# A change to a kernel

A Trainium2 kernel in raw Bass. Each change is traced through the code before it is run; then its result is given, and at the end why.

## The inputs

From the reference program:

~~~python
kernel_name = 'mk_decoder_preln_d2_seqx_r8_105e98'
~~~

The reference program's inputs, by name, type and shape:

~~~text
x: float32 [16, 128, 256]
ctx_1024: float32 [16, 128, 128]
mask_BxS2_bf1: bool [16, 128]
L0_attn_Wqkv: float32 [768, 256]
L0_attn_Wout: float32 [256, 256]
L0_xattn_Wq: float32 [256, 2048]
L0_xattn_Wk: float32 [128, 2048]
L0_xattn_Wv: float32 [128, 2048]
L0_xattn_Wo: float32 [2048, 256]
L0_xattn_gq: float32 [128]
L0_xattn_gk: float32 [128]
L0_ffn_router_weight: float32 [8, 256]
L0_ffn_sh_gate: float32 [1024, 256]
L0_ffn_sh_up: float32 [1024, 256]
L0_ffn_sh_down: float32 [256, 1024]
L0_ffn_r_gate: float32 [128, 256]
L0_ffn_r_up: float32 [128, 256]
L0_ffn_r_down: float32 [256, 128]
L1_attn_Wq: float32 [256, 256]
L1_attn_bq: float32 [256]
L1_attn_Wk: float32 [256, 64]
L1_attn_bk: float32 [64]
L1_attn_Wv: float32 [256, 64]
L1_attn_bv: float32 [64]
L1_attn_Wo: float32 [256, 256]
L1_attn_bo: float32 [256]
L1_xattn_Wq: float32 [256, 2048]
L1_xattn_Wk: float32 [128, 1024]
L1_xattn_Wv: float32 [128, 1024]
L1_xattn_Wo: float32 [2048, 256]
L1_ffn_gate_w: float32 [1024, 256]
L1_ffn_up_w: float32 [1024, 256]
L1_ffn_down_w: float32 [256, 1024]
~~~

## The kernel

This version passes the check below. Parts that the changes do not touch are left out, as marked.

~~~python
import numpy as np
import concourse.bass as bass
from concourse import mybir
from contextlib import ExitStack
F32 = mybir.dt.float32
BF16 = mybir.dt.bfloat16
F32R = mybir.dt.float32r
I32 = mybir.dt.int32
HIGH_BITS = -(1 << 12)
ALU = mybir.AluOpType
ACT = mybir.ActivationFunctionType
AX = mybir.AxisListType
P = 128
BATCHES = 16
PARTS = ((0, 0), (0, 1), (1, 0))
EMBED = 256
# ... lines 17 to 19 left out
def nonneg(count):
    return max(count, 0) if isinstance(count, int) else count
class Chain:
    def __init__(self, engine, sem, per):
        self.engine, self.sem, self.per = engine, sem, per
# ... lines 25 to 42 left out
class Core:
    def __init__(self, nc, ctx):
        self.nc, self.ctx = nc, ctx
        self.x = ctx.enter_context(nc.sbuf_tensor("x", [P, BATCHES * EMBED], F32))
        self.mean = ctx.enter_context(nc.sbuf_tensor("mean", [P, BATCHES], F32))
        self.variance = ctx.enter_context(nc.sbuf_tensor("variance", [P, BATCHES], F32))
        self.rstd = ctx.enter_context(nc.sbuf_tensor("rstd", [P, BATCHES], F32))
        self.minus_half = ctx.enter_context(nc.sbuf_tensor("minus_half", [P, BATCHES], F32))
        self.ident = ctx.enter_context(nc.sbuf_tensor("ident", [P, P], F32))
        self.ident_bf = ctx.enter_context(nc.sbuf_tensor("ident_bf", [P, P], BF16))
        self.minus_ident_bf = ctx.enter_context(nc.sbuf_tensor("minus_ident_bf", [P, P], BF16))
        self.ones_bf = ctx.enter_context(nc.sbuf_tensor("ones_bf", [P, P], BF16))
        self.ones = ctx.enter_context(nc.sbuf_tensor("ones", [P, P], F32))
        self.gains = ctx.enter_context(nc.sbuf_tensor("gains", [P, 2], F32))
        self.least_scale = ctx.enter_context(nc.sbuf_tensor("least_scale", [P, 1], F32))
        self.grouped_columns = ctx.enter_context(nc.sbuf_tensor("grouped_columns", [P, 3 * EC + 8], F32))
        self.grouped_row = ctx.enter_context(nc.sbuf_tensor("grouped_row", [1, EMBED], F32))
        self.mask = ctx.enter_context(nc.sbuf_tensor("mask", [P, BATCHES], mybir.dt.uint8))
        self.constants_loaded = ctx.enter_context(nc.semaphore("constants_loaded"))
        self.region = [ctx.enter_context(nc.sbuf_tensor("weights_even", [P, 10240], F32)), None]
        self.banks = [ctx.enter_context(nc.psum_tensor(f"bank{n}", [P, 512], F32)) for n in range(8)]
        self.semaphores = [[ctx.enter_context(nc.semaphore(f"layer_{parity}_{k}")) for k in range(SEMAPHORES)]
                           for parity in ("even", "odd")]
        self.x_loaded = [ctx.enter_context(nc.semaphore(f"x_loaded_{c}")) for c in range(4)]
        self.weights_loaded = [ctx.enter_context(nc.semaphore(f"weights_loaded_{n}")) for n in range(6)]
# ... lines 68 to 71 left out
class Layer:
    def __init__(self, core, n, name, ctx):
        self.parity, self.used = n % 2, 0
        self.core, self.nc, self.name, self.ctx = core, core.nc, name, ctx
        self.h = self.sbuf("h", [P, EMBED], F32)
        self.hT = self.sbuf("hT", [P, EC, P], F32)
        self.stats = self.sbuf("stats", [P, 6], F32)
        self.passed = self.sbuf("passed", [P, 1], F32)
        self.mean_var = self.sbuf("mean_var", [P, 2], F32)
        self.h_ready = self.sem("h_ready")
        self.hT_filled = self.sem("hT_filled")
        self.hT_ready = self.sem("hT_ready")
        self.y_filled = self.sem("y_filled")
        self.x_updated = self.sem("x_updated")
        self.tail_chain = self.sem("tail_chain")
    def sbuf(self, name, shape, dtype=F32):
        return self.ctx.enter_context(self.nc.sbuf_tensor(f"{self.name}_{name}", shape, dtype))
    def sem(self, name):
        self.used += 1
        return self.core.semaphores[self.parity][self.used - 1]
    def clear_last_layers_semaphores(self, sp):
        last = [s.num for s in self.core.semaphores[1 - self.parity]]
# ... lines 94 to 127 left out
class Statistics:
    def __init__(self, layer, name, batches):
        self.core, self.batches = layer.core, batches
        self.stats = layer.sbuf(f"{name}_stats", [P, batches, 6])
        self.mean_var = layer.sbuf(f"{name}_mean_var", [P, batches, 2])
        self.stats_ready, self.mean_var_ready = layer.sem(f"{name}_stats_ready"), layer.sem(f"{name}_mean_var_ready")
        self.variance_ready, self.rstd_ready = layer.sem(f"{name}_variance_ready"), layer.sem(f"{name}_rstd_ready")
    def dve(self, dve, first, k=1):
        core, columns = self.core, slice(first, first + self.batches)
# ... lines 137 to 147 left out
    def pool_rstd(self, pool, first, k=1):
        core, columns = self.core, slice(first, first + self.batches)
# ... lines 150 to 154 left out
def setup(nc, core, x_dram, ident_dram, weights, dram):
    with ExitStack() as ctx:
        layer = Layer(core, 1, "setup", ctx)
# ... lines 158 to 162 left out
        def _(sp):
# ... lines 164 to 175 left out
        def _(pool):
# ... lines 177 to 183 left out
        def _(act):
# ... lines 185 to 188 left out
        def _(dve):
            dve.wait_ge(core.x_loaded[0], 16)
            stats.dve(dve, 0)
def load_weights(sp, core, n, dram, places=None, parts=2):
    columns = dram.shape[1]
# ... lines 194 to 203 left out
def batch_there(b):
    return not isinstance(b, int) or 0 <= b < BATCHES
def causal_attention(nc, core, dram, weights, next_weights, high_weights, low_weights):
# ... lines 207 to 209 left out
    SCALE = float(D) ** -0.5
# ... lines 211 to 214 left out
    with ExitStack() as ctx:
        layer = Layer(core, n, "causal", ctx)
        sem, sbuf = layer.sem, layer.sbuf
        region = core.region[n]
        at = 0
        def place(columns, pattern=None, **sizes):
# ... lines 221 to 246 left out
        SLICE = SPLIT_COLUMNS // BATCHES
# ... lines 248 to 280 left out
        def _(sp):
# ... lines 282 to 285 left out
        def _(pool):
# ... lines 287 to 305 left out
            def split_weights(b, s):
# ... lines 307 to 311 left out
                pool.tensor_tensor(slice_of(high_weights, b), part, slice_of(low_weights, b).bitcast(F32),
                                   ALU.subtract).then_inc(weights_split, 1)
# ... lines 314 to 326 left out
        def _(act):
# ... lines 328 to 332 left out
            def copy_headsT(b):
                act.wait_ge(headsT_filled, b + 1)
                act.wait_ge(layer.y_filled, nonneg(b))
# ... lines 336 to 365 left out
            def copy_values(b, s):
                act.wait_ge(constants_ready, 2)
                act.wait_ge(v_filled, b + 1)
                act.wait_ge(layer.y_filled, nonneg(b - 2))
# ... lines 370 to 403 left out
        def _(dve):
# ... lines 405 to 440 left out
            def update_x(b):
                dve.wait_ge(layer.y_filled, b + 1)
# ... lines 443 to 483 left out
        def _(pe):
# ... lines 485 to 549 left out
            def project_heads(b):
# ... lines 551 to 554 left out
                last.then_inc(layer.y_filled, 1)
# ... lines 556 to 602 left out
                    scores(t + 1, 1 - s, 1)
                    scores_transposed(t + 1, 1 - s, 0)
            batches(pe, step)
BLOCK = 32
FP8_MAX, LEAST_SCALE = 448.0, 1e-30
LEAST_NORMAL = 2.0 ** -6
# ... lines 609 to 619 stand in the diff
                                    core.least_scale[:, 0:1].to_broadcast([P, scratch.blocks]), ALU.mult, ALU.max)
def dve_scale(dve, core, source, scratch, step, done):
    step(dve.tensor_reduce(scratch.largest[:, :], source.rearrange("p (b k) -> p b k", k=BLOCK), AX.X,
                           ALU.max, apply_absolute_value=True))
    step(dve_block_scale(dve, core, scratch))
    step(dve.reciprocal(scratch.inverse[:, :], scratch.scale[:, :]))
    step(dve.tensor_tensor(scratch.scaled[:, :].rearrange("p (b k) -> p b k", k=BLOCK),
                           source.rearrange("p (b k) -> p b k", k=BLOCK),
                           scratch.inverse[:, :].unsqueeze(2).to_broadcast([P, scratch.blocks, BLOCK]), ALU.mult))
    step(dve.tensor_scalar(scratch.rounder[:, :].bitcast(I32), scratch.scaled[:, :].bitcast(I32), EXPONENT_BITS, None,
                           ALU.bitwise_and))
    dve.tensor_scalar(scratch.rounder[:, :], scratch.rounder[:, :], LEAST_NORMAL, ROUNDER, ALU.max, ALU.mult)\
       .then_inc(done, 1)
def pool_round(pool, scratch, out, step, done):
# ... lines 634 to 657 left out
def normed_cross_attention(nc, core, dram, next_weights, high_weights, low_weights):
# ... lines 659 to 663 left out
    with ExitStack() as ctx:
        layer = Layer(core, n, "cross1", ctx)
        sem, sbuf = layer.sem, layer.sbuf
# ... lines 667 to 678 left out
        high = [sbuf(f"high{s}", [P, EC + 1, P], F32R) for s in range(2)]
        low = [sbuf(f"low{s}", [P, EC + 1, P], F32R) for s in range(2)]
# ... lines 681 to 688 left out
        bank_q, bank_k, bank_qT, bank_kT, bank_scores, bank_probsT, bank_out, bank_y = core.banks
# ... lines 690 to 714 left out
        def _(sp):
# ... lines 716 to 728 left out
        def _(pool):
# ... lines 730 to 752 left out
            def low_context(b, s):
                pool.wait_ge(context_high, b + 1)
                pool.tensor_tensor(context_halves[s][1][:, :], context[s][:, :],
                                   context_halves[s][0][:, :].bitcast(F32), ALU.subtract).then_inc(context_low, 1)
# ... lines 757 to 773 left out
        def _(act):
# ... lines 775 to 791 left out
            def exponentials(i, x):
# ... lines 793 to 795 left out
                for j in range(PER):
                    last = act.activation(probs[x][:, j, :], bank_scores[:, j * P:(j + 1) * P], ACT.Exp,
                                          scale=q_rms[x][:, j:j + 1], bias=shift[x][:, j:j + 1],
# ... lines 799 to 804 left out
            def square_k(i):
                act.wait_ge(k_filled, i + 1)
                act.wait_ge(k_summed, nonneg(i))
                act.activation(k_squares, four(bank_k), ACT.Square, scale=float(D) ** -0.5).then_inc(k_squared, 1)
# ... lines 809 to 812 left out
            def copy_kT(i, x):
                act.wait_ge(kT_filled, i + 1)
                act.wait_ge(scores_filled, nonneg(i - 1))
                act.activation(kT[x], four(bank_kT), ACT.Copy, scale=gain[:, 0:1]).then_inc(kT_ready, 1)
# ... lines 817 to 847 left out
        def _(dve):
            def fused_lows(k):
                dve.wait_ge(fused_high, k + 1)
                dve.tensor_tensor(fused_weights(k, 1), fused_banks[k][:, :], fused_weights(k, 0).bitcast(F32),
                                  ALU.subtract).then_inc(fused_low, 1)
# ... lines 853 to 874 left out
            def make_low_heads(i, x):
                dve.wait_ge(heads_high, i + 1)
                dve.tensor_tensor(heads[x][1][:, :, :], four(bank_out), heads[x][0][:, :, :].bitcast(F32),
                                  ALU.subtract).then_inc(heads_low, 1)
# ... lines 879 to 890 left out
            def make_low(b, s):
                dve.wait_ge(high_ready, b + 1)
                dve.tensor_tensor(low[s][:, :, :], bank_kT[:, 0:EMBED + P].rearrange("p (c t) -> p c t", t=P),
                                  high[s][:, :, :].bitcast(F32), ALU.subtract).then_inc(halves_ready, 1)
# ... lines 895 to 940 left out
        def _(pe):
# ... lines 942 to 961 left out
            def add_halves(out, s, chunks, first_column, g):
                jobs = [(c, a, b) for c in chunks for a, b in PARTS]
                for k, (c, a, b) in enumerate(jobs):
                    at = first_column + c % EC * HEADS * D + g * PER * D
                    half = (high, low)[a][s]
# ... lines 967 to 1017 left out
            def add_output(i, x, b, s, g):
# ... lines 1019 to 1021 left out
                jobs = [(g * PER + j, j, a, c) for j in range(PER) for a, c in PARTS]
# ... lines 1023 to 1059 left out
INTER = 1024
GATE_UP_JOBS, TURNED_EARLY = 2 * EC * INTER // 512, 4
def gate_up_job(k):
    return k % (2 * EC) // EC, k % EC, k // (2 * EC)
def job_source(weights, k, i):
    w, c, half = gate_up_job(k)
    at = w * EC * INTER + (4 * half + i) * EMBED + c * P
    return weights[:, at:at + P]
def job_target(split, k):
    w, c, half = gate_up_job(k)
    at = w * EC * INTER + c * INTER + half * 512
    return split[:, at:at + 512]
def masked_cross_attention(nc, core, dram, next_weights, quantised_h, split):
# ... lines 1073 to 1075 left out
    BOTH = 2
# ... lines 1077 to 1079 left out
    SCALE = float(D) ** -0.5
# ... lines 1081 to 1083 left out
    with ExitStack() as ctx:
        layer = Layer(core, n, "cross4", ctx)
        sem, sbuf = layer.sem, layer.sbuf
# ... lines 1087 to 1117 left out
        SLICE = 3 * EC * 1024 // BATCHES
        scratch = [Scratch(layer, f"weights{k}", SLICE) for k in range(2)]
# ... lines 1120 to 1123 left out
        scratch_h = Scratch(layer, "h", BOTH * EMBED, (h_scaled_at, h_rounder_at))
# ... lines 1125 to 1132 left out
        bank_probsT, bank_out, bank_y = core.banks[4], core.banks[5], core.banks[6:8]
# ... lines 1134 to 1167 left out
        def _(sp):
# ... lines 1169 to 1186 left out
        def _(pool):
# ... lines 1188 to 1197 left out
            def round_h(q, part):
# ... lines 1199 to 1207 left out
                else:
                    pool.wait_ge(h_round_chain, base + 2)
                    pool.tensor_tensor(quantised_h[:, bass.ds(q * BOTH * EMBED, BOTH * EMBED)]
# ... lines 1211 to 1213 left out
                                       .to_broadcast([P, scratch_h.blocks, BLOCK]), ALU.mult).then_inc(h_rounded, 1)
            def low_context(p, s):
                pool.wait_ge(context_high, p + 1)
                pool.tensor_tensor(context_split[s][1][:, :, :], context[s][:, :, :],
                                   context_split[s][0][:, :, :].bitcast(F32), ALU.subtract).then_inc(context_low, 1)
# ... lines 1219 to 1240 left out
        def _(act):
            def normalise_h(b):
                act.wait_ge(h_shift_ready, 2 if b >= LEFT_BY_ONE else 1)
                act.wait_ge(layer.hT_filled, nonneg(b))
                act.activation(layer.h[:, :], core.batch_x(b), ACT.Identity, bias=core.column(h_shift, b),
                               scale=core.column(core.rstd, b)).then_inc(layer.h_ready, 1)
# ... lines 1247 to 1254 left out
            for k in range(FUSED):
                act.wait_ge(fused_filled, k + 1)
                act.activation(fused_weights(k, 0), core.banks[FUSED_BANKS[k]][:, :], ACT.Copy).then_inc(fused_high, 1)
# ... lines 1258 to 1266 left out
            def exponentials(i, x):
# ... lines 1268 to 1270 left out
                for j in range(JOBS):
                    last = act.activation(probs[x][:, j, :], bank_scores[x][:, j * P:(j + 1) * P], ACT.Exp,
                                          scale=SCALE, bias=shift[x][:, j:j + 1], accum_out=sums[x][:, j:j + 1])
# ... lines 1274 to 1295 left out
            def normalise(q):
                act.wait_ge(normed_shift_ready, q + 1)
                act.wait_ge(h_scaled, nonneg(q))
                for k in range(BOTH):
                    last = act.activation(normed[:, k * EMBED:(k + 1) * EMBED], core.batch_x(BOTH * q + k),
                                          ACT.Identity, bias=normed_shift[:, k:k + 1],
                                          scale=core.column(core.rstd, BOTH * q + k))
                last.then_inc(normed_ready, 1)
            def copy_late_weights(jobs):
                act.wait_ge(q_filled, GROUPS * PAIRS)
                for k in jobs:
                    act.wait_ge(turned_filled, k + 1)
                    act.activation(job_target(split[0], k), core.banks[k][:, :], ACT.Copy).then_inc(turned_high, 1)
# ... lines 1309 to 1336 left out
        def _(dve):
# ... lines 1338 to 1363 left out
            def inverse_h(q):
                dve.wait_ge(h_scale_chain, H_STEPS * q + 1)
                dve_block_scale(dve, core, scratch_h).then_inc(h_scale_chain, 1)
                dve.wait_ge(h_scale_chain, H_STEPS * q + 2)
                dve.reciprocal(scratch_h.inverse[:, :], scratch_h.scale[:, :]).then_inc(h_scale_chain, 1)
# ... lines 1369 to 1382 left out
            def make_low_hT(b, s, k):
                dve.wait_ge(high_ready, b + 1)
                dve.tensor_tensor(hT[s][1][:, :, k, :], bank_h[:, 0:EMBED].rearrange("p (c t) -> p c t", c=EC),
                                  hT[s][0][:, :, k, :].bitcast(F32), ALU.subtract).then_inc(low_ready, 1)
            for k in range(FUSED):
                dve.wait_ge(fused_high, k + 1)
                dve.tensor_tensor(fused_weights(k, 1), core.banks[FUSED_BANKS[k]][:, :],
                                  fused_weights(k, 0).bitcast(F32), ALU.subtract).then_inc(fused_low, 1)
                if k in TURNED_AFTER:
                    make_low_hT(TURNED_AFTER.index(k), 0, TURNED_AFTER.index(k))
            def make_low_heads(i, x):
                dve.wait_ge(heads_high, i + 1)
                dve.tensor_tensor(heads[x][1][:, :, :], four(bank_out), heads[x][0][:, :, :].bitcast(F32),
                                  ALU.subtract).then_inc(heads_low, 1)
# ... lines 1397 to 1476 left out
        def _(pe):
# ... lines 1478 to 1508 left out
            def project_q(i, p, s, g):
# ... lines 1510 to 1514 left out
                jobs = [(c, a, b) for c in range(EC) for a, b in PARTS]
# ... lines 1516 to 1543 left out
            def weigh_context(i, p, s, g):
# ... lines 1545 to 1548 left out
                jobs = [(k, a, b) for a, b in ((0, 0), (1, 0), (0, 1)) for k in range(BOTH)]
# ... lines 1550 to 1556 left out
            def add_output(i, x, p, s, g):
# ... lines 1558 to 1560 left out
                jobs = [(k, j, a, b) for k in range(BOTH) for j in range(PER) for a, b in PARTS]
# ... lines 1562 to 1566 left out
            def turn_late_weights(jobs):
                pe.wait_ge(slice_rounded, -(-2 * EC * INTER // SLICE))
# ... lines 1569 to 1599 left out
def gated_mlp(nc, core, dram, next_weights):
    n = 2
    INTER, EXPERTS = 1024, 8
    TILES = INTER // P + 1
    QUAD = 4
# ... lines 1605 to 1610 left out
    with ExitStack() as ctx:
        layer = Layer(core, n, "mlp", ctx)
        sem, sbuf = layer.sem, layer.sbuf
# ... lines 1614 to 1622 left out
        inner = [sbuf(f"inner{s}", [P, QUAD * P]) for s in range(2)]
# ... lines 1624 to 1627 left out
        gap, ratio, both, share, weight_half = (sbuf(f"router{k}", [P, QUAD]) for k in range(5))
        bank_h, bank_y = core.banks[0:2], core.banks[6:8]
        bank_gate, bank_up = [core.banks[2], core.banks[4]], [core.banks[3], core.banks[5]]
# ... lines 1631 to 1653 left out
        def _(sp):
# ... lines 1655 to 1657 left out
        def _(pool):
            def low_inner(i):
                pool.wait_ge(inner_high, i + 1)
                pool.wait_ge(tile_down, downs(i - 2))
                pool.tensor_tensor(halves[i % 2][1][:, :], inner[i % 2][:, :],
                                   halves[i % 2][0][:, :].bitcast(F32), ALU.subtract).then_inc(inner_low, 1)
# ... lines 1664 to 1677 left out
        def _(act):
# ... lines 1679 to 1684 left out
            def high_h(q):
                for c in range(EC):
                    act.wait_ge(layer.hT_filled, EC * q + c + 1)
                    act.wait_ge(tile_filled, TILES * q)
                    act.activation(hT[0][:, c, :], bank_h[c][:, :], ACT.Copy).then_inc(high_ready, 1)
            def tanh_of_gate(i):
                act.wait_ge(tile_filled, i + 1)
                act.wait_ge(gated_ready, nonneg(i - 1))
                act.activation(tanh[i % 2][:, :], bank_gate[i % 2][:, :], ACT.Tanh, scale=0.5).then_inc(tanh_ready, 1)
            def high_inner(i):
# ... lines 1695 to 1697 left out
                act.activation(halves[i % 2][0][:, :], inner[i % 2][:, :], ACT.Copy).then_inc(inner_high, 1)
# ... lines 1699 to 1723 left out
        def _(dve):
            share_step = Chain(dve, share_chain, 3)
            tail_step = Chain(dve, layer.tail_chain, STATISTICS_STEPS)
            def low_weights(k):
                dve.wait_ge(weights_high, k + 1)
                dve.tensor_tensor(of_tile(split_weights[1], k), of_tile(region, k),
                                  of_tile(split_weights[0], k).bitcast(F32), ALU.subtract).then_inc(weights_low, 1)
            def normalise(q, j):
# ... lines 1732 to 1735 left out
                dve.tensor_scalar(h[:, j, :], core.batch_x(b), core.column(core.mean, b), core.column(core.rstd, b),
                                  ALU.subtract, ALU.mult).then_inc(layer.h_ready, 1)
# ... lines 1738 to 1770 left out
            def add_routed(q):
                dve.wait_ge(tile_down, downs(TILES * q))
# ... lines 1773 to 1830 left out
        def _(pe):
# ... lines 1832 to 1839 left out
            def route_strips(q):
# ... lines 1841 to 1844 left out
                jobs = [(half, c) for half in range(2) for c in range(EC)]
# ... lines 1846 to 1857 left out
            def gate_and_up(i, k):
# ... lines 1859 to 1861 left out
                jobs = [(c, a, b) for c in range(EC) for a, b in PARTS]
# ... lines 1863 to 1903 left out
def grouped_attention(nc, core, dram, next_weights):
# ... lines 1905 to 1910 left out
    SCALE = float(D) ** -0.5
    VW = 2 * D
    TILE = 2 * VW
    with ExitStack() as ctx:
        layer = Layer(core, n, "grouped", ctx)
        sem, sbuf = layer.sem, layer.sbuf
# ... lines 1917 to 1920 left out
        columns = core.grouped_columns
# ... lines 1922 to 1957 left out
        def values_of(s, first, width):
            tiles = values[s].rearrange("p (i x) -> p i x", i=EC)[:, :, 0:P]
# ... lines 1960 to 1969 left out
        def _(sp):
# ... lines 1971 to 1973 left out
        def _(pool):
# ... lines 1975 to 2014 left out
        def _(act):
# ... lines 2016 to 2035 left out
            def copy_values(b, s):
                act.wait_ge(constants_ready, 2)
                act.wait_ge(v_filled, b + 1)
                act.wait_ge(layer.y_filled, nonneg(b - 2))
# ... lines 2040 to 2062 left out
            def copy_headsT(b):
                act.wait_ge(headsT_filled, b + 1)
                act.wait_ge(layer.y_filled, nonneg(b))
                act.activation(headsT[:, :, :], bank_misc[:, EMBED:2 * EMBED].rearrange("p (c t) -> p c t", c=EC),
                               ACT.Copy).then_inc(headsT_ready, 1)
            def normalise(b):
                act.wait_ge(layer.hT_filled, nonneg(b))
                act.activation(layer.h[:, :], core.batch_x(b), ACT.Identity, bias=core.column(h_shift, b),
                               scale=core.column(core.rstd, b)).then_inc(layer.h_ready, 1)
# ... lines 2072 to 2117 left out
        def _(dve):
# ... lines 2119 to 2148 left out
            def update_x(b):
                dve.wait_ge(layer.y_filled, b + 1)
# ... lines 2151 to 2185 left out
        def _(pe):
# ... lines 2187 to 2275 left out
            def project_heads(b):
# ... lines 2277 to 2280 left out
                last.then_inc(layer.y_filled, 1)
# ... lines 2282 to 2323 left out
def mx_mlp(nc, core, dram, out, quantised_h, split):
    n = 5
    TILES = INTER // P
    HALVES = INTER // 512
    WEIGHT_JOBS = 3 * EC * INTER // 512
    SCALE_STEPS = 5
    VERY_LAST, PIECES = BATCHES - 1, 2
    PIECE = INTER // HALVES // PIECES
    TILES_A_PIECE = PIECE // P
    with ExitStack() as ctx:
        layer = Layer(core, n, "mx", ctx)
        sem, sbuf = layer.sem, layer.sbuf
        raw = core.region[n % 2]
        w_down = core.region[1 - n % 2][:, 0:EC * INTER].rearrange("p (i n) -> p i n", i=TILES)
# ... lines 2338 to 2351 stand in the diff
        weight_banks = [core.banks[k] for k in (5, 6, 7, 3)]
        last_banks = [bank_turn[1], bank_h]
        scale_chain, inner_scaled = sem("scale_chain"), sem("inner_scaled")
        round_chain, inner_rounded = sem("pool_chain"), sem("inner_rounded")
        h_chain, h_scaled, h_pool_chain, h_done = sem("h_chain"), sem("h_scaled"), sem("h_pool_chain"), sem("h_done")
# ... lines 2357 to 2365 stand in the diff
        block = ctx.enter_context(nc.Block())
        def late(t):
            return QUANTISED_AHEAD + t - 2 if isinstance(t, int) and 2 <= t < 2 + BATCHES - QUANTISED_AHEAD else None
        def batches(engine, step):
            for t in range(4):
                step(t, t % 2)
# ... lines 2372 to 2377 left out
        def _(sp):
# ... lines 2379 to 2385 left out
                sp.wait_ge(stored[s], 16 * BATCHES // 2)
        @block.gpsimd
        def _(pool):
            inner_step = Chain(pool, round_chain, 2 * HALVES)
            h_step = Chain(pool, h_pool_chain, 2)
            def round_h(b):
# ... lines 2392 to 2403 stand in the diff
                    round_h(late(t))
                if batch_there(t - 1):
                    round_inner(t - 1, 1 - s)
            batches(pool, step)
        @block.scalar
        def _(act):
            def normalise(b):
                act.wait_ge(shift_ready, 1)
                act.wait_ge(h_scaled, b - QUANTISED_AHEAD)
                act.activation(normed[:, :], core.batch_x(b), ACT.Identity, bias=core.column(shift, b),
                               scale=core.column(core.rstd, b)).then_inc(normed_ready, 1)
            def fetch_h(b):
                if isinstance(b, int) and b >= QUANTISED_AHEAD:
                    act.wait_ge(h_done, b - QUANTISED_AHEAD + 1)
                act.wait_ge(layer.hT_filled, nonneg(b))
                act.activation(layer.h[:, :], batch_of(quantised_h, b), ACT.Copy).then_inc(layer.h_ready, 1)
            def turned_to_sbuf(jobs):
                for k in jobs:
                    act.wait_ge(weights_filled, k - TURNED_EARLY + 1)
                    if k < GATE_UP_JOBS:
                        act.activation(job_target(split[0], k), weight_banks[k - TURNED_EARLY][:, :], ACT.Copy)\
# ... lines 2425 to 2441 stand in the diff
                act.activation(hT[0][:, :, :], bank_h[:, 0:EMBED].rearrange("p (c t) -> p c t", c=EC), ACT.Copy)\
                   .then_inc(high_ready, 1)
# ... lines 2444 to 2452 stand in the diff
                    turned_to_sbuf(range(TURNED_EARLY, GATE_UP_JOBS))
                for j in range(HALVES):
# ... lines 2455 to 2461 stand in the diff
                if isinstance(t, int) and t == 1:
                    turned_to_sbuf(range(GATE_UP_JOBS, WEIGHT_JOBS))
                if batch_there(t):
                    copy_high(t)
                if late(t + 1) is not None:
                    normalise(late(t + 1))
# ... lines 2468 to 2471 left out
        def _(dve):
            inner_step = Chain(dve, scale_chain, SCALE_STEPS * HALVES)
# ... lines 2474 to 2484 left out
            def scale_inner(i, j):
                dve.wait_ge(inner_rounded, nonneg(i - HALVES + 1))
                dve_scale(dve, core, bank_gate[j][:, :], scratch[j], inner_step, inner_scaled)
            def round_last_half():
                dve.wait_ge(inner_scaled, HALVES * BATCHES)
                dve.wait_ge(innerT_filled, HALVES * (VERY_LAST - 1))
                for k in range(PIECES):
                    part = slice(k * PIECE, (k + 1) * PIECE)
                    blocks = slice(k * PIECE // BLOCK, (k + 1) * PIECE // BLOCK)
                    scaled, rounder = scratch[1].scaled[:, part], scratch[1].rounder[:, part]
                    dve.tensor_tensor(scaled, scaled, rounder, ALU.add).then_inc(last_chain, 1)
                    dve.wait_ge(last_chain, 2 * k + 1)
                    dve.tensor_tensor(scaled, scaled, rounder, ALU.subtract).then_inc(last_chain, 1)
                    dve.wait_ge(last_chain, 2 * k + 2)
                    dve.tensor_tensor(inner_q[VERY_LAST % 2][:, 512 + k * PIECE:512 + (k + 1) * PIECE]
                                      .rearrange("p (b k) -> p b k", k=BLOCK),
                                      scaled.rearrange("p (b k) -> p b k", k=BLOCK),
                                      scratch[1].scale[:, blocks].unsqueeze(2)
                                      .to_broadcast([P, PIECE // BLOCK, BLOCK]), ALU.mult).then_inc(last_rounded, 1)
            def make_low(b):
# ... lines 2505 to 2510 stand in the diff
                dve.tensor_tensor(result[s][:, :], bank_y[:, 0:EMBED], core.batch_x(b), ALU.add)\
                   .then_inc(result_ready, 1)
            left.dve(dve, LEFT_BY_PAIR)
            def make_low_weights():
                for k in range(TURNED_EARLY, GATE_UP_JOBS):
                    dve.wait_ge(weights_ready, k - TURNED_EARLY + 1)
                    dve.tensor_tensor(job_target(split[1], k), weight_banks[k - TURNED_EARLY][:, :],
                                      job_target(split[0], k).bitcast(F32), ALU.subtract).then_inc(weights_low, 1)
            def step(t, s):
                if isinstance(t, int) and t == 1:
# ... lines 2521 to 2524 left out
                if batch_there(t - 3) and t - 3 != VERY_LAST - 1:
                    add_to_x(t - 3, 1 - s)
                if late(t) is not None:
                    scale_h(late(t))
                if batch_there(t - 1):
                    inner_step.start(t - 1)
                    for j in range(HALVES):
                        i = HALVES * (t - 1) + j
# ... lines 2533 to 2544 stand in the diff
            def turn_weights(jobs):
                for k in jobs:
                    for i in range(4):
                        last = pe.transpose(weight_banks[k - TURNED_EARLY][:, i * P:(i + 1) * P], job_source(raw, k, i),
                                            core.ident[:, :])
                    last.then_inc(weights_filled, 1)
            def turn_down(jobs):
                for k in jobs:
                    pe.wait_ge(weights_ready, k - TURNED_EARLY - 1)
                    for i in range(4):
                        tile, c = 2 * (k - GATE_UP_JOBS) + i // EC, i % EC
                        at = 2 * EC * INTER + c * INTER + tile * P
                        last = pe.transpose(bank_turn[k % 2][:, i * P:(i + 1) * P], raw[:, at:at + P], core.ident[:, :])
                    last.then_inc(weights_filled, 1)
            turn_weights((4, 5))
            def project(b, j):
                pe.wait_ge(low_ready, b + 1)
                pe.wait_ge(scale_chain, nonneg(SCALE_STEPS * (HALVES * (b - 1) + j) + 4))
                jobs = [(c, x, y) for c in range(EC) for x, y in PARTS]
                for bank, weights in ((bank_gate[j], w_gate), (bank_up[j], w_up)):
                    for m, (c, x, y) in enumerate(jobs):
                        last = pe.matmul(bank[:, :], hT[x][:, c, :], weights[y][:, c, j * 512:(j + 1) * 512],
                                         start=(m == 0), stop=(m == len(jobs) - 1))
# ... lines 2568 to 2574 stand in the diff
                last.then_inc(innerT_filled, 1)
            def turn_h(b):
                pe.wait_ge(low_ready, nonneg(b))
                pe.wait_ge(layer.h_ready, b + 1)
# ... lines 2579 to 2597 stand in the diff
                    return range(half + TILES_A_PIECE * k, half + TILES_A_PIECE * (k + 1))
                def turn_piece(k):
                    pe.wait_ge(last_rounded, k + 1)
                    for i, m in enumerate(tiles_of(k)):
                        last = pe.transpose(last_banks[k][:, i * P:(i + 1) * P], inner_q[s][:, m * P:(m + 1) * P],
                                            core.ident[:, :])
# ... lines 2604 to 2618 stand in the diff
                    return
                for j in range(HALVES):
                    if isinstance(t, int) and t == 1 and j == 1:
                        pe.wait_ge(weights_low, GATE_UP_JOBS - TURNED_EARLY)
                    if batch_there(t - 1):
                        project(t - 1, j)
                    if batch_there(t - 2):
                        turn_inner(t - 2, s, j)
                if isinstance(t, int) and t == 1:
                    turn_down(range(GATE_UP_JOBS, WEIGHT_JOBS))
                if batch_there(t):
                    turn_h(t)
                if isinstance(t, int) and t == 0:
# ... lines 2632 to 2638 stand in the diff
    return a.reshape(*a.shape[:-1], -1, 8, 2).swapaxes(-1, -2).reshape(a.shape)
def rotary_tables(tokens, head_dim):
    f32 = np.float32
    inverse = f32(1.0) / f32(10000.0) ** (np.arange(0, head_dim, 2, dtype=f32) / f32(head_dim))
    angles = np.outer(np.arange(tokens, dtype=f32), inverse)
    angles = np.concatenate([angles, angles], axis=-1).astype(f32)
    sign = np.where(np.arange(head_dim) % 2 == 0, -1, 1).astype(f32)
# ... lines 2646 to 2668 left out
def by_inner_tile(gate, up, down):
    tiles = [slice(k, k + P) for k in range(0, gate.shape[0], P)]
# ... lines 2671 to 2691 left out
        core = Core(nc, ctx)
# ... lines 2693 to 2733 left out
~~~

## The check

Each version is built for the chip and then run in the instruction-level simulator with its race detector on. The run must end, and the outputs must be finite and agree with the reference within bounds. A version can fail by a data race, a semaphore race, a deadlock, NaN or inf, wrong values, a read of memory that it has not written, or a refusal by the build. The simulator fills memory that was never written with NaN and refuses most reads of bytes that still belong to an earlier tile.

## Change 1, to the kernel above

~~~diff
--- before.py
+++ after.py
@@ -609,11 +609,11 @@
 ROUNDER = 1.5 * 2.0 ** 20
 EXPONENT_BITS = 0x7F800000
 class Scratch:
-    def __init__(self, layer, name, columns, places=None):
+    def __init__(self, layer, name, columns, places=None, largest=None):
         blocks = columns // BLOCK
         self.columns, self.blocks = columns, blocks
-        self.largest, self.scale, self.inverse = (layer.sbuf(f"{name}_{x}", [P, blocks])
-                                                  for x in ("largest", "scale", "inverse"))
+        self.largest = layer.sbuf(f"{name}_largest", [P, blocks]) if largest is None else largest
+        self.scale, self.inverse = (layer.sbuf(f"{name}_{x}", [P, blocks]) for x in ("scale", "inverse"))
         self.scaled, self.rounder = places or (layer.sbuf(f"{name}_{x}", [P, columns]) for x in ("scaled", "rounder"))
 def dve_block_scale(dve, core, scratch):
     return dve.scalar_tensor_tensor(scratch.scale[:, :], scratch.largest[:, :], 1.0 / FP8_MAX,
@@ -2338,14 +2338,18 @@
         w_gate, w_up = ([w[:, k * EC * INTER:(k + 1) * EC * INTER].rearrange("p (c n) -> p c n", c=EC) for w in split]
                         for k in range(2))
         hT = [sbuf(f"{name}_hT", [P, EC, P], F32R) for name in ("high", "low")]
-        scratch = [Scratch(layer, f"inner{j}", INTER // HALVES) for j in range(HALVES)]
-        scratch_h = Scratch(layer, "h", EMBED)
+        inner_blocks, after_y = INTER // HALVES // BLOCK, core.banks[7][:, EMBED:]
+        scratch = [Scratch(layer, f"inner{j}", INTER // HALVES,
+                           largest=after_y[:, j * inner_blocks:(j + 1) * inner_blocks]) for j in range(HALVES)]
+        scratch_h = Scratch(layer, "h", EMBED,
+                            largest=after_y[:, HALVES * inner_blocks:HALVES * inner_blocks + EMBED // BLOCK])
         normed = sbuf("normed", [P, EMBED])
         normed_ready = sem("normed_ready")
         shift = sbuf("shift", [P, BATCHES])
         silu = [sbuf(f"silu{j}", [P, 512]) for j in range(HALVES)]
         inner_q = [sbuf(f"inner_q{s}", [P, INTER]) for s in range(2)]
-        innerT = sbuf("innerT", [P, TILES, P])
+        innerT = [sbuf(f"{half}_innerT", [P, TILES, P], F32R) for half in ("high", "low")]
+        down_split = [sbuf(f"{half}_down", [P, TILES, EMBED], F32R) for half in ("high", "low")]
         result = [sbuf(f"result{s}", [P, EMBED]) for s in range(2)]
         bank_h, bank_turn, bank_y = core.banks[0], core.banks[5:7], core.banks[7]
         bank_gate, bank_up = [core.banks[1], core.banks[3]], [core.banks[2], core.banks[4]]
@@ -2357,9 +2361,10 @@
         weights_filled, weights_ready, weights_low = sem("weights_filled"), sem("weights_ready"), sem("weights_low")
         shift_ready, high_ready, low_ready = sem("shift_ready"), sem("high_ready"), sem("low_ready")
         half_filled, silu_ready, inner_ready = sem("half_filled"), sem("silu_ready"), sem("inner_ready")
-        innerT_filled, innerT_ready = sem("innerT_filled"), sem("innerT_ready")
+        innerT_filled, innerT_high, innerT_low = sem("innerT_filled"), sem("innerT_high"), sem("innerT_low")
+        down_low = sem("down_low")
         last_chain, last_rounded = sem("last_chain"), sem("last_rounded")
-        last_turned, last_copied = sem("last_turned"), sem("last_copied")
+        last_turned, last_high, last_low = sem("last_turned"), sem("last_high"), sem("last_low")
         result_ready = sem("result_ready")
         stored = [sem(f"stored{s}") for s in range(2)]
         left = Statistics(layer, "left", BATCHES - LEFT_BY_PAIR)
@@ -2392,12 +2397,20 @@
                 h_step.start(b - QUANTISED_AHEAD)
                 pool.wait_ge(h_scaled, b - QUANTISED_AHEAD + 1)
                 pool_round(pool, scratch_h, batch_of(quantised_h, b), h_step, h_done)
+            def low_down_weights(jobs):
+                for k in jobs:
+                    pool.wait_ge(weights_ready, GATE_UP_JOBS - TURNED_EARLY + k + 1)
+                    tiles = slice(2 * k, 2 * k + 2)
+                    pool.tensor_tensor(down_split[1][:, tiles, :], w_down[:, tiles, :],
+                                       down_split[0][:, tiles, :].bitcast(F32), ALU.subtract).then_inc(down_low, 1)
             def round_inner(b, s):
                 inner_step.start(b)
                 pool.wait_ge(innerT_filled, nonneg(HALVES * (b - 1)))
                 for j in range(HALVES if b != VERY_LAST else HALVES - 1):
                     pool.wait_ge(inner_scaled, HALVES * b + j + 1)
                     pool_round(pool, scratch[j], inner_q[s][:, j * 512:(j + 1) * 512], inner_step, inner_rounded)
+                    if isinstance(b, int) and b == 0:
+                        low_down_weights((2 * j, 2 * j + 1))
             left.pool_rstd(pool, LEFT_BY_PAIR)
             def step(t, s):
                 if late(t) is not None:
@@ -2425,17 +2438,19 @@
                            .then_inc(weights_ready, 1)
                     else:
                         m = 2 * (k - GATE_UP_JOBS)
+                        act.activation(down_split[0][:, m:m + 2, :].rearrange("p i n -> p (i n)"),
+                                       bank_turn[k % 2][:, :], ACT.Copy)
                         act.activation(w_down[:, m:m + 2, :].rearrange("p i n -> p (i n)"), bank_turn[k % 2][:, :],
                                        ACT.Copy).then_inc(weights_ready, 1)
             def silu_of_gate(i, j):
                 act.wait_ge(half_filled, i + 1)
                 act.wait_ge(inner_ready, nonneg(i - HALVES + 1))
                 act.activation(silu[j][:, :], bank_gate[j][:, :], ACT.Silu).then_inc(silu_ready, 1)
-            def copy_innerT(b, j):
+            def copy_high_innerT(b, j):
                 act.wait_ge(innerT_filled, HALVES * b + j + 1)
                 act.wait_ge(layer.y_filled, nonneg(b))
-                act.activation(innerT[:, 4 * j:4 * j + 4, :], bank_turn[j].rearrange("p (i t) -> p i t", i=4),
-                               ACT.Copy).then_inc(innerT_ready, 1)
+                act.activation(innerT[0][:, 4 * j:4 * j + 4, :], bank_turn[j].rearrange("p (i t) -> p i t", i=4),
+                               ACT.Copy).then_inc(innerT_high, 1)
             def copy_high(b):
                 act.wait_ge(layer.hT_filled, b + 1)
                 act.wait_ge(half_filled, nonneg(HALVES * b))
@@ -2444,9 +2459,9 @@
             def copy_last_piece(k):
                 act.wait_ge(last_turned, k + 1)
                 first = TILES // HALVES + TILES_A_PIECE * k
-                act.activation(innerT[:, first:first + TILES_A_PIECE, :],
+                act.activation(innerT[0][:, first:first + TILES_A_PIECE, :],
                                last_banks[k][:, 0:PIECE].rearrange("p (i t) -> p i t", t=P),
-                               ACT.Copy).then_inc(last_copied, 1)
+                               ACT.Copy).then_inc(last_high, 1)
             fetch_h(0)
             def step(t, s):
                 if isinstance(t, int) and t == 1:
@@ -2455,7 +2470,7 @@
                     if batch_there(t - 1):
                         silu_of_gate(HALVES * (t - 1) + j, j)
                     if batch_there(t - 2) and (t - 2, j) != (VERY_LAST, 1):
-                        copy_innerT(t - 2, j)
+                        copy_high_innerT(t - 2, j)
                 if t - 2 == VERY_LAST:
                     for k in range(PIECES):
                         copy_last_piece(k)
@@ -2505,6 +2520,16 @@
                 dve.wait_ge(high_ready, b + 1)
                 dve.tensor_tensor(hT[1][:, :, :], bank_h[:, 0:EMBED].rearrange("p (c t) -> p c t", c=EC),
                                   hT[0][:, :, :].bitcast(F32), ALU.subtract).then_inc(low_ready, 1)
+            def make_low_innerT(b, j):
+                dve.wait_ge(innerT_high, HALVES * b + j + 1)
+                dve.tensor_tensor(innerT[1][:, 4 * j:4 * j + 4, :], bank_turn[j].rearrange("p (i t) -> p i t", i=4),
+                                  innerT[0][:, 4 * j:4 * j + 4, :].bitcast(F32), ALU.subtract).then_inc(innerT_low, 1)
+            def make_low_last_piece(k):
+                dve.wait_ge(last_high, k + 1)
+                first = TILES // HALVES + TILES_A_PIECE * k
+                dve.tensor_tensor(innerT[1][:, first:first + TILES_A_PIECE, :],
+                                  last_banks[k][:, 0:PIECE].rearrange("p (i t) -> p i t", t=P),
+                                  innerT[0][:, first:first + TILES_A_PIECE, :].bitcast(F32), ALU.subtract)                   .then_inc(last_low, 1)
             def add_to_x(b, s):
                 dve.wait_ge(layer.y_filled, b + 1)
                 dve.wait_ge(stored[s], nonneg(16 * (b // 2) if isinstance(b, int) else (b - s) * 8))
@@ -2533,12 +2558,18 @@
                         gate(i, j)
                         if j == 1 and batch_there(t):
                             make_low(t)
+                        if batch_there(t - 2):
+                            make_low_innerT(t - 2, j)
                         scale_inner(i, j)
                     if t - 1 == VERY_LAST:
                         add_to_x(t - 2, s)
                         round_last_half()
                 elif batch_there(t):
                     make_low(t)
+                if t - 2 == VERY_LAST:
+                    make_low_innerT(VERY_LAST, 0)
+                    for k in range(PIECES):
+                        make_low_last_piece(k)
             batches(dve, step)
         @block.tensor
         def _(pe):
@@ -2568,7 +2599,7 @@
                 last.then_inc(half_filled, 1)
             def turn_inner(b, s, j):
                 pe.wait_ge(inner_rounded, HALVES * b + j + 1)
-                pe.wait_ge(innerT_ready, nonneg(HALVES * (b - 1) + j + 1))
+                pe.wait_ge(innerT_low, nonneg(HALVES * (b - 1) + j + 1))
                 for m in range(4 * j, 4 * j + 4):
                     last = pe.transpose(bank_turn[j][:, m % 4 * P:(m % 4 + 1) * P], inner_q[s][:, m * P:(m + 1) * P],
                                         core.ident[:, :])
@@ -2579,19 +2610,22 @@
                 for c in range(EC):
                     last = pe.transpose(bank_h[:, c * P:(c + 1) * P], layer.h[:, c * P:(c + 1) * P], core.ident[:, :])
                 last.then_inc(layer.hT_filled, 1)
+            def down_products(tiles, parts, first=False, last=False):
+                jobs = [(m, a, b) for m in tiles for a, b in parts]
+                for k, (m, a, b) in enumerate(jobs):
+                    product = pe.matmul(bank_y[:, 0:EMBED], innerT[a][:, m, :], down_split[b][:, m, :],
+                                        start=(first and k == 0), stop=(last and k == len(jobs) - 1))
+                return product
+            WITH_HIGH, WITH_LOW = ((0, 0), (0, 1)), ((1, 0),)
             def down(b):
                 pe.wait_ge(result_ready, nonneg(b))
-                for m in range(TILES):
-                    if m % 4 == 0:
-                        pe.wait_ge(innerT_ready, HALVES * b + m // 4 + 1)
-                    last = pe.matmul(bank_y[:, 0:EMBED], innerT[:, m, :], w_down[:, m, :],
-                                     start=(m == 0), stop=(m == TILES - 1))
-                last.then_inc(layer.y_filled, 1)
-            def down_tiles(tiles):
-                for m in tiles:
-                    last = pe.matmul(bank_y[:, 0:EMBED], innerT[:, m, :], w_down[:, m, :],
-                                     start=(m == 0), stop=(m == TILES - 1))
-                return last
+                for j in range(HALVES):
+                    tiles = range(4 * j, 4 * j + 4)
+                    pe.wait_ge(innerT_high, HALVES * b + j + 1)
+                    down_products(tiles, WITH_HIGH, first=(j == 0))
+                    pe.wait_ge(innerT_low, HALVES * b + j + 1)
+                    product = down_products(tiles, WITH_LOW, last=(j == HALVES - 1))
+                product.then_inc(layer.y_filled, 1)
             def last_batch(s):
                 half = TILES // HALVES
                 def tiles_of(k):
@@ -2604,15 +2638,18 @@
                     last.then_inc(last_turned, 1)
                 turn_inner(VERY_LAST, s, 0)
                 pe.wait_ge(result_ready, VERY_LAST)
-                pe.wait_ge(innerT_ready, HALVES * VERY_LAST + 1)
-                down_tiles(range(half // 2))
+                pe.wait_ge(innerT_high, HALVES * VERY_LAST + 1)
+                down_products(range(half), WITH_HIGH, first=True)
                 turn_piece(0)
-                down_tiles(range(half // 2, half))
+                pe.wait_ge(innerT_low, HALVES * VERY_LAST + 1)
+                down_products(range(half), WITH_LOW)
                 turn_piece(1)
                 for k in range(PIECES):
-                    pe.wait_ge(last_copied, k + 1)
-                    last = down_tiles(tiles_of(k))
-                last.then_inc(layer.y_filled, 1)
+                    pe.wait_ge(last_high, k + 1)
+                    down_products(tiles_of(k), WITH_HIGH)
+                    pe.wait_ge(last_low, k + 1)
+                    product = down_products(tiles_of(k), WITH_LOW, last=(k == PIECES - 1))
+                product.then_inc(layer.y_filled, 1)
             def step(t, s):
                 if t - 2 == VERY_LAST:
                     last_batch(s)
@@ -2632,7 +2669,7 @@
                     turn_weights((6, 7))
                 if batch_there(t - 2):
                     if isinstance(t, int) and t == 2:
-                        pe.wait_ge(weights_ready, WEIGHT_JOBS - TURNED_EARLY)
+                        pe.wait_ge(down_low, WEIGHT_JOBS - GATE_UP_JOBS)
                     down(t - 2)
             batches(pe, step)
 def evens_first(a):
~~~

### Trace

1. The diff, hunk by hunk:
 - `Scratch` takes an optional `largest`. `scale` and `inverse` stay in SBUF.
 - In `mx_mlp`, the three `largest` buffers become `core.banks[7][:, EMBED:]` slices: columns 256:272, 272:288 and 288:296.
 - `innerT` becomes an F32R pair, and `down_split` (an F32R pair of [P, 8, 256]) is new.
 - Semaphores: `innerT_high`, `innerT_low`, `down_low`, `last_high` and `last_low` replace `innerT_ready` and `last_copied`, three more in all.
 - Pool: `low_down_weights` runs inside `round_inner` of batch 0.
 - ACT: a second copy of each turned down job is added, and the innerT copies go to `innerT[0]`.
 - DVE: `make_low_innerT` and `make_low_last_piece` are added.
 - PE: `turn_inner` waits on `innerT_low`; `down_products`, `down` and `last_batch` are rewritten; the step 2 wait is on `down_low`.

2. Legality of `largest` in PSUM. `after_y` is 256 columns wide and 40 are used. `tensor_reduce` writes fp32 there, a 4-byte dtype, which VectorE may write. `scalar_tensor_tensor` reads one PSUM tensor, `largest`; `core.least_scale` is in SBUF. Does Pool touch it? `low_down_weights` does not. The body of `pool_round` is left out, though `scale`, `scaled` and `rounder` are what a rounding needs. No operand fault is shown.

3. Space. `innerT` adds 4 KiB per partition and `down_split` adds 2·8·256·4 = 16384 bytes; the move saves 160 bytes. The layer's total cannot be formed because allocations are left out. `SEMAPHORES` is also left out, so three more names cannot be checked.

4. Early users of bank 7. `weight_banks[2]` is bank 7, written by PE for k=6 at t=0 over all 512 columns. At t=1 ACT copies it, and DVE reads it in `make_low_weights` after `weights_ready` 3. The first `scale_inner(0, 0)` comes later on DVE in the same step. The weights are consumed before `largest` lands on them if `gate(0, 0)`, which comes between and whose body is left out, waits for DVE's own earlier work.

5. Down weights. Jobs 8..11 alternate banks 5 and 6. ACT writes `down_split[0]` and then `w_down`, with the increment on the second. Job 8 gives `weights_ready` 5. Pool waits 4+k+1 = 5, 6, 7, 8 for k=0..3, matching tiles 0:2 to 6:8. PE waits `down_low` 4 = 12-8. Both halves are written before `down(0)`.

6. Does Pool waiting inside batch 0 form a cycle? At t=1 Pool waits for weights 5 and 6. ACT reaches them after `silu_of_gate(0)` and `silu_of_gate(1)`, whose `inner_ready` waits are 0. PE reaches `turn_down` after `project(0, 1)` and `weights_low` 4, and job 10 needs only `weights_ready` 5. `scale_inner(1, 1)` waits `inner_rounded` 0. None of these waits for Pool's later work, so the cycle is not there.

7. A middle trip, t=5, b=3. PE runs `project(4, 0)`, then `turn_inner(3, s, 0)`, waiting `innerT_low` 5, which is `make_low_innerT(2, 0)` of the previous step. ACT waits `innerT_filled` 7 and `y_filled` 3, then increments `innerT_high` to 7. DVE waits 7, subtracts and raises `innerT_low` to 7. For j=1, DVE does `make_low(5)` first. It waits `high_ready` 6, which ACT gives after copying innerT half 1 and after PE's `turn_h(5)`; neither needs `innerT_low` 8. No deadlock. Overwriting `innerT[1]` is ordered behind `down(2)` by `y_filled` 3 through `innerT_high`.

8. Last batch, t=17. PE's `turn_inner(15, s, 0)` waits `innerT_low` 29, already met. DVE's tail gives `innerT_low` 31 from `innerT_high` 31. `turn_piece(0)` reuses bank 6 after `last_rounded` 1, which DVE raises after `make_low_innerT(14, 1)`. Pieces cover tiles 4,5 and 6,7. The products sum high·high, high·low and low·high; the start flag falls only on the first and stop on the last. The arithmetic closes.

9. Who else is in bank 7 while PE accumulates? `down(3)` at t=5 writes `bank_y[:, 0:EMBED]`, all partitions of bank 7. Its waits are `result_ready` 3, `innerT_high` 7, `innerT_low` 7, `innerT_high` 8 and `innerT_low` 8. On DVE the order is `make_low_innerT(3, 1)`, which raises `innerT_low` to 8, and then at once `scale_inner(9, 1)`. That calls `dve_scale(..., scratch[1], ...)`, whose `tensor_reduce` writes bank 7 columns 272:288 and whose `dve_block_scale` reads them.

10. Is there a wait that separates them? `scale_inner` waits `inner_rounded` ≥ 8, which is Pool's earlier batches and has no tie to `down(3)`. The printed `dve_scale` waits on nothing from PE. PE's last four matmuls, tiles 4 to 7 of `WITH_LOW`, are released by `innerT_low` 8, the same event that precedes the DVE reduction. Nothing in `down` waits on `scale_chain`. The next PE wait on it is `project(4+1, j)`, after `down(3)`. Nothing makes the DVE write wait for `y_filled` 4 either; that wait sits in `add_to_x(3)` in the next step. The two are unordered.

11. Do disjoint columns excuse it? No. The Trainium skill's PSUM page says two engines on one bank and one 32-partition quadrant at once raise a collision even at disjoint columns, and that the guard must be by bank and quadrant. Both accesses span 128 partitions, so every quadrant is shared. Releasing both sides from one semaphore step makes real overlap likely in every middle trip.

12. Other accesses of the same kind. `scale_h(late(t))` at t=2 and t=3 uses columns 288:296 and comes before the `gate` calls; its body is left out. `add_to_x(t-3)` before it waits for the previous `down` when t ≥ 3, and the current `down` needs `innerT_low`, made later on DVE, only for its low part. `WITH_HIGH` of half 0 needs `innerT_high`, not `innerT_low`, but PE first passes `turn_h`. `scale_inner(2, 0)` at t=2 is similarly unordered with `down(0)`: PE can start on `innerT_high` 1 after `turn_h(2)`, and `gate(3, 1)` does not hold `down`. `start=True` clears written-bits over the whole bank but keeps the data, so values alone would survive.

13. Forecast. The synchronization of the split operands traces clean, as do the arithmetic and the down-weight handoff. The fault is bank 7, shared by the TensorE accumulation and VectorE's `largest` with no wait between them, first possible at t=2. It should be reported as a PSUM bank conflict. The remaining risks are unseen space or semaphore limits, and a detector that compares only byte ranges, in which case it would pass.

Verdict before the run: it fails with a data race (chance of passing: 30 in 100).

### Result

The version failed with a data race.

~~~text
PsumBankConflict: PSUM bank conflict (core 0): PE WRITE(bank7) and the earlier DVE WRITE(bank7) both use PSUM bank 7, partitions 0-31, and nothing orders them: the earlier instruction is DVE instruction #2299 and engine PE is only synchronized with DVE instructions through #2281.
Prior Instruction I-23881 : DVE TensorReduce wait:S[layer_odd_10]>=2 out=[dt.float32@bank7_set+272:[[512, 128], [1, 16]]] in=[dt.float32@bank3_set:[[512, 128], [32, 16], [1, 32]]] op=AluOpType.max axis=AxisListType.X apply_absolute_value=True  update:S[layer_odd_7]++1
Current Instruction I-24595 :  PE Matmult wait:S[layer_odd_25]>=1 out=[dt.float32@bank7_set:[[512, 128], [1, 256]]] in=[dt.float32r@mx_high_down_set:[[2048, 128], [1, 256]], dt.float32r@mx_high_innerT_set:[[1024, 128], [1, 128]]] start_tensor_calc=True stop_tensor_calc=False tile_size=(128, 128) tile_position=(0, 0) 
~~~

## Trying a fix

Steps 9 to 12 found it. DVE #2299 is `scale_inner(3, 1)` (`inner_rounded` 2, bank7+272); the PE matmul is `down(0)` behind `innerT_high` 1, synchronized only through #2281. `largest` can leave PSUM without more SBUF; `inverse` is free until the reciprocal. All three buffers move.

~~~diff
--- before.py
+++ after.py
@@ -613,6 +613,6 @@
         blocks = columns // BLOCK
         self.columns, self.blocks = columns, blocks
-        self.largest = layer.sbuf(f"{name}_largest", [P, blocks]) if largest is None else largest
         self.scale, self.inverse = (layer.sbuf(f"{name}_{x}", [P, blocks]) for x in ("scale", "inverse"))
+        self.largest = self.inverse if largest == "inverse" else layer.sbuf(f"{name}_largest", [P, blocks])
         self.scaled, self.rounder = places or (layer.sbuf(f"{name}_{x}", [P, columns]) for x in ("scaled", "rounder"))
 def dve_block_scale(dve, core, scratch):
@@ -2339,9 +2339,6 @@
                         for k in range(2))
         hT = [sbuf(f"{name}_hT", [P, EC, P], F32R) for name in ("high", "low")]
-        inner_blocks, after_y = INTER // HALVES // BLOCK, core.banks[7][:, EMBED:]
-        scratch = [Scratch(layer, f"inner{j}", INTER // HALVES,
-                           largest=after_y[:, j * inner_blocks:(j + 1) * inner_blocks]) for j in range(HALVES)]
-        scratch_h = Scratch(layer, "h", EMBED,
-                            largest=after_y[:, HALVES * inner_blocks:HALVES * inner_blocks + EMBED // BLOCK])
+        scratch = [Scratch(layer, f"inner{j}", INTER // HALVES, largest="inverse") for j in range(HALVES)]
+        scratch_h = Scratch(layer, "h", EMBED, largest="inverse")
         normed = sbuf("normed", [P, EMBED])
         normed_ready = sem("normed_ready")
~~~

The scaling code no longer keeps `largest` in bank 7, so this conflict goes, and SBUF use stays that of the failing version, which was built. `largest` is last read by `dve_block_scale`, before the reciprocal overwrites `inverse`. The risk is that the left-out `Chain` does not wait after every step, or that the left-out `pool_round` or `scale_h` reads `inverse`; both are unlikely. A later fault that the first one hid is also possible. Chance of passing: 84 in 100.

The patched version passed the check.

The run confirms that `largest` can share `inverse` in each of the three scratches; the patched version was not run on a chip. The patch cures the fault: these reductions no longer touch bank 7. It gives up the placement in PSUM but keeps the saved SBUF bytes. That `Chain` waits after each step, and that `pool_round` and `scale_h` leave `inverse` alone, was assumed from left-out lines. The `scratch_h` alias was not tested alone.

## Why change 1 failed

The rule that decides the case is on the Trainium skill's PSUM page: two engines are kept apart by bank and quadrant, since disjoint columns still collide. The reduce and the matmul each had waits, but none tied one to the other. A chip would be harmed if the two overlap (not run). Before change 1, every `largest` was in SBUF, so no `down` product could meet it in a bank.

The trace in hindsight. Steps 9 to 11 decided it, with the right cause. They worked a later trip, `scale_inner(9, 1)` against `down(3)`; step 12 moved to t=2 and named `scale_inner(2, 0)` with `down(0)`. The reported pair is `scale_inner(3, 1)` with `down(0)`. The result settles the closing doubt of step 13: the detector compares banks, since columns 272:288 and 0:256 do not overlap. The build also got past the space and semaphore doubts of step 3. The `scale_h` exposure in step 12 rested on a left-out body, and the message does not report it; the patched version has that `largest` in SBUF too, so it is gone there.

To carry over. When a VectorE scratch buffer is moved into unused columns of a PSUM bank, check that each of its accesses is ordered with every TensorE write and every ScalarE access to that bank and quadrant. Choose a bank whose other accesses are already ordered with the scratch's first and last use, or share an SBUF buffer that is dead while the scratch is live.
